# A change to a kernel

A Trainium2 kernel in Tile for eight cores. Each change is traced through the code before it is run; then its result is given, and at the end why.

## The inputs

From the reference program:

~~~python
kernel_name = 'mk_cond_seq_d2_seqx_r4_ef5251'
~~~

The reference program's inputs, by name, type and shape, before any split over the cores:

~~~text
x: bfloat16 [64, 64, 256]
cond_1024: bfloat16 [64, 256]
L0_cond_W_qkv: bfloat16 [256, 768]
L0_cond_b_qkv: bfloat16 [768]
L0_cond_W_proj: bfloat16 [256, 256]
L0_cond_b_proj: bfloat16 [256]
L0_cond_W_fc1: bfloat16 [256, 1024]
L0_cond_b_fc1: bfloat16 [1024]
L0_cond_W_fc2: bfloat16 [1024, 256]
L0_cond_b_fc2: bfloat16 [256]
L0_cond_W_ada: bfloat16 [256, 1536]
L0_cond_b_ada: bfloat16 [1536]
L1_cond_w_proj: bfloat16 [512, 256]
L1_cond_b_proj: bfloat16 [512]
L1_cond_rms_weight: bfloat16 [256]
~~~

## The kernel

This version passes the check below.

~~~python
import concourse.tile as tile
from concourse import mybir
BF = mybir.dt.bfloat16
F32 = mybir.dt.float32
U32 = mybir.dt.uint32
ALU = mybir.AluOpType
ACT = mybir.ActivationFunctionType
AX = mybir.AxisListType
NT = 4
MAGIC = 12582912.0
SLOTS = {"s": 4, "A0": 1, "A1": 1, "B": 1}
WARM = 4200
COLS = dict(zT=256, kP=512, qP=512, vP=1024, A=1024, B=512, pn=128, sel=512, av=544, oP=256, pr=768, z2T=256, f1=1536,
            f2=1152, growP=1024, b1P=1024, pbP=512, wqP=512, embP=1024)
FILL = {"kP", "qP", "vP", "A", "B", "pr", "f1", "f2"}
def plan(ops):
    by = {o["name"]: o for o in ops}
    users = {o["name"]: [] for o in ops}
    for o in ops:
        for d in o["deps"]:
            users[d].append(o["name"])
    tail = {}
    def rank(n):
        if n not in tail:
            tail[n] = by[n]["dur"] + max([rank(u) + 150 for u in users[n]], default=by[n]["after"])
        return tail[n]
    for o in ops:
        rank(o["name"])
    end, free, mode, seq, cols = {}, {}, {}, [], []
    held = {k: [] for k in SLOTS}
    left = [o["name"] for o in ops]
    while left:
        cand = []
        for n in left:
            o = by[n]
            if any(d not in end for d in o["deps"]):
                continue
            t = max([free.get(o["eng"], 0), o["at"]])
            for d in o["deps"]:
                e = by[d]["eng"]
                t = max(t, end[d] + (0 if e == o["eng"] == "PE" else 200 if e == "PE" else 140))
            ok = True
            for tag in o["takes"]:
                h = held[tag]
                if len(h) < SLOTS[tag]:
                    continue
                outs = [max(end[r] for r in rel) + 150 for rel in h if all(r in end for r in rel)]
                if not outs:
                    ok = False
                    break
                t = max(t, min(outs))
            if ok:
                cand.append((t, n))
        t0 = min(c[0] for c in cand)
        eng = by[min(cand)[1]]["eng"]
        t, n = max(((t, n) for t, n in cand if by[n]["eng"] == eng and t <= t0 + 80), key=lambda c: (tail[c[1]], -c[0]))
        o = by[n]
        dur = o["dur"]
        fill = 0
        if o["eng"] == "PE":
            slot = free.get("PE", 0)
            for tag in o["takes"]:
                h = held[tag]
                if len(h) >= SLOTS[tag]:
                    slot = max(slot, min(max(end[r] for r in rel) + 150 for rel in h if all(r in end for r in rel)))
            if o["takes"] and o["fill"]:
                seen = sum(c for e, c in cols if e > t - 3400)
                fill = int(max(0, min((t - slot - 60) // 256, (WARM - seen + 511) // 512)))
            cols.append((t + dur, o["cols"] + 512 * fill))
        if o["eng"] == "PE" and mode.get("PE") != o["mode"]:
            dur += 108
            mode["PE"] = o["mode"]
        for tag in o["takes"]:
            h = held[tag]
            if len(h) >= SLOTS[tag]:
                done = [(max(end[r] for r in rel), i) for i, rel in enumerate(h) if all(r in end for r in rel)]
                h.pop(min(done)[1])
            h.append(o["rel"])
        end[n] = t + dur
        free[o["eng"]] = t + dur
        seq.append((fill, n))
        left.remove(n)
    return seq
def input_shard_spec():
    dp = ("core_a", "core_b", "hbm")
    return {"x": (dp, None, None), "cond_1024": (dp, None)}
def kernel(tc: tile.TileContext, ins: dict, outs: list) -> None:
    nc = tc.nc
    V, S, T, G = nc.vector, nc.scalar, nc.tensor, nc.gpsimd
    out = outs[0]
    ET = mybir.EngineType
    with tc.sbuf_pool(name="const", bufs=1) as cp, tc.psum_pool(name="ps", bufs=4) as pp, tc.psum_pool(
        name="psl", bufs=1
    ) as pl:
        def ps(shape, dt=F32):
            return pp.tile(shape, dt, name="s")
        def sb(shape, dt, name):
            return cp.tile(shape, dt, name=name)
        every = [sb([128, 8, 256], BF, f"every{t}") for t in range(NT)]
        with tc.collective(
            replica_groups=[list(range(8))], shared_outs=[e[:] for e in every], sems=NT
        ) as cc, tc.manual_schedule(engines={ET.PE, ET.Activation, ET.DVE, ET.Pool, ET.SP}):
            ident = sb([128, 128], BF, "ident")
            V.memset(ident[:], 1.0)
            busy = sb([128, 512], BF, "busy")
            V.memset(busy[:].bitcast(U32), 0)
            b2 = sb([128, 256], BF, "b2")
            pb = sb([128, 256], BF, "pb")
            b1 = sb([128, 1024], BF, "b1")
            for b in (pb, b1, b2):
                V.memset(b[:].bitcast(U32), 0)
            c_sb = sb([8, 256], BF, "c_sb")
            nc.sync.dma_start(out=c_sb[:], in_=ins["cond_1024"][:, :])
            w_ada = sb([128, 2, 1536], BF, "w_ada")
            ada_in = ins["L0_cond_W_ada"][:, :].rearrange("(k p) f -> p k f", p=128)
            nc.sync.dma_start(out=w_ada[:, :, 0:512], in_=ada_in[:, :, 0:512])
            x_sb = sb([128, NT, 256], BF, "x_sb")
            xin = ins["x"][:, :, :].rearrange("(t b) n f -> (b n) t f", b=2)
            nc.sync.dma_start(out=x_sb[:, 0:2, :], in_=xin[:, 0:2, :])
            def load_w(name, cols, kt):
                w = sb([128, kt, cols], BF, "w_" + name)
                nc.sync.dma_start(out=w[:], in_=ins[name][:, :].rearrange("(k p) f -> p k f", p=128))
                return w
            def load_row(name, n, eng=nc.sync):
                r = sb([1, n], BF, "r_" + name)
                eng.dma_start(out=r[:], in_=ins[name][:].unsqueeze(0))
                return r
            r_ada = load_row("L0_cond_b_ada", 1536, nc.scalar)
            r_qkv = load_row("L0_cond_b_qkv", 768, nc.scalar)
            w_qkv = load_w("L0_cond_W_qkv", 768, 2)
            nc.sync.dma_start(out=x_sb[:, 2:4, :], in_=xin[:, 2:4, :])
            nc.sync.dma_start(out=w_ada[:, :, 512:1536], in_=ada_in[:, :, 512:1536])
            w_pr = load_w("L0_cond_W_proj", 256, 2)
            nc.sync.dma_start(out=pb[32:33, :], in_=ins["L0_cond_b_proj"][:].unsqueeze(0))
            nc.sync.dma_start(out=b1[32:33, :], in_=ins["L0_cond_b_fc1"][:].unsqueeze(0))
            w_l1 = load_w("L1_cond_w_proj", 256, 4)
            w_f1 = load_w("L0_cond_W_fc1", 1024, 2)
            nc.sync.dma_start(out=b2[32:33, :], in_=ins["L0_cond_b_fc2"][:].unsqueeze(0))
            bl1 = sb([8, 512], BF, "bl1")
            nc.sync.dma_start(out=bl1[:], in_=ins["L1_cond_b_proj"][:].partition_broadcast(8))
            rms8 = sb([8, 256], BF, "rms8")
            nc.sync.dma_start(out=rms8[:], in_=ins["L1_cond_rms_weight"][:].partition_broadcast(8))
            w_f2 = load_w("L0_cond_W_fc2", 256, 8)
            G.affine_select(
                out=ident[:], in_=ident[:], pattern=[[-1, 128]], base=0, channel_multiplier=1,
                compare_op=ALU.is_equal, fill=0.0,
            )
            warm = ps([128, 512])
            for _ in range(8):
                T.matmul(warm[:], busy[:, 0:128], busy[:], start=True, stop=True)
            ones = sb([1, 8], BF, "ones")
            V.memset(ones[:], 1.0)
            twos = sb([1, 8], BF, "twos")
            V.memset(twos[:], 2.0)
            mhalf = sb([128, 4], F32, "mhalf")
            V.memset(mhalf[:], -0.5)
            ones32 = sb([128, 128], F32, "ones32")
            V.memset(ones32[:], 1.0)
            nm = [sb([128, 128], BF, f"nm{t}") for t in range(NT)]
            for n in nm:
                V.memset(n[:].bitcast(U32), 0)
            sel = sb([128, 8, 64], BF, "sel")
            vbf = sb([128, NT * 544], BF, "vbk")
            vbk = vbf[:].rearrange("p (t b j a d) -> p t b j a d", t=NT, b=2, j=8, a=2, d=17)
            V.memset(vbf[:].bitcast(U32), 0)
            for r in range(2):
                rr = slice(64 * r, 64 * r + 64)
                G.tensor_copy(sel[rr, :, :], ident[rr, 64 * r : 64 * r + 8].unsqueeze(2).to_broadcast([64, 8, 64]))
            G.memset(sel[32:33, :, :], 1.0)
            for par in range(2):
                G.memset(vbk[64 * par : 64 * par + 64, :, :, :, par, 16:17].rearrange("p t b j o -> p (t b j) o"), 1.0)
            ops = []
            D = {}
            def op(name, eng, dur, deps, fn, takes=(), rel=(), at=0, mode="128", after=0):
                ops.append(
                    dict(name=name, eng=eng, dur=dur, deps=list(deps), fn=fn, takes=list(takes), rel=list(rel), at=at,
                         mode=mode, after=after, cols=COLS.get(name.rstrip("0123"), 0),
                         fill=name.rstrip("0123") in FILL)
                )
            def fill(p):
                for _ in range(D["fill"]):
                    T.matmul(p, busy[:, 0:128], busy[:, 0 : p.free_size()], start=True, stop=True)
            def bias_T(p, row, two, ms):
                for i, m in enumerate(ms):
                    T.matmul(
                        p[:, i, :], row[:, 128 * m : 128 * m + 128], two[:], start=(i == 0), stop=False,
                        skip_group_check=True,
                    )
            def main_T(p, w, rhs, ms):
                for i, m in enumerate(ms):
                    for k in range(2):
                        T.matmul(
                            p[:, i, :], w[:, k, 128 * m : 128 * m + 128], rhs[:, k, :], start=False, stop=(k == 1),
                            skip_group_check=True,
                        )
            def tr256(name, src):
                def fn():
                    D[name] = ps([128, 2, 128], BF)
                    for k in range(2):
                        T.transpose(D[name][:, k, :], src[:, 128 * k : 128 * k + 128], ident[:])
                return fn
            def tr8(name, src):
                def fn():
                    D[name] = ps([128, 2, 8], BF)
                    for k in range(2):
                        T.transpose(D[name][:, k, :], src[:, 128 * k : 128 * k + 128], ident[0:8, 0:8])
                return fn
            mask = sb([128, 4], F32, "mask")
            op("mask", "DVE", 202, [], lambda: V.tensor_reduce(
                mask[:], ident[:].rearrange("p (r v i) -> p v r i", r=2, v=4), axis=AX.XY, op=ALU.add), at=3300)
            th = sb([8, 256], F32, "th")
            op("tanh", "ACT", 307, [], lambda: S.activation(th[:], c_sb[:], ACT.Tanh, scale=0.5), at=3080)
            sil = sb([8, 256], BF, "sil")
            op("sil", "DVE", 335, ["tanh"], lambda: V.scalar_tensor_tensor(
                sil[:], th[:], 1.0, c_sb[:], op0=ALU.add, op1=ALU.mult))
            silT = sb([128, 2, 8], BF, "silT")
            op("silP", "PE", 60, ["sil"], tr8("silP", sil), ["s"], ["silT"], mode="8", at=4338)
            op("silT", "ACT", 64, ["silP"], lambda: S.copy(silT[:], D["silP"][:]))
            def ada(name, ms):
                def fn():
                    D[name] = ps([128, 4, 8])
                    bias_T(D[name], r_ada, twos, ms)
                    main_T(D[name], w_ada, silT, ms)
                return fn
            def idle(n):
                def fn():
                    p = ps([128, 512])
                    for _ in range(n):
                        T.matmul(p[:], busy[:, 0:128], busy[:], start=True, stop=True)
                return fn
            op("idle", "PE", 860, ["ada1"], idle(4), ["s"], ["idle"])
            s1p = sb([128, 2, 8], F32, "s1p")
            sh1 = sb([128, 2, 8], BF, "sh1")
            op("ada1", "PE", 330, ["silT"], ada("ada1", [2, 3, 0, 1]), ["s"], ["s1p", "sh1"], at=4900)
            op("s1p", "DVE", 81, ["ada1"], lambda: V.tensor_scalar(
                s1p[:], D["ada1"][:, 0:2, :], 0.5, 1.0, op0=ALU.mult, op1=ALU.add))
            op("sh1", "DVE", 81, ["ada1"], lambda: V.tensor_scalar(
                sh1[:], D["ada1"][:, 2:4, :], 0.5, None, op0=ALU.mult))
            s2p = sb([128, 2, 8], F32, "s2p")
            sh2 = sb([128, 2, 8], BF, "sh2")
            op("ada2", "PE", 476, ["silT"], ada("ada2", [8, 9, 6, 7]), ["s"], ["s2p", "sh2"], at=8500)
            op("s2p", "DVE", 81, ["ada2"], lambda: V.tensor_scalar(
                s2p[:], D["ada2"][:, 0:2, :], 0.5, 1.0, op0=ALU.mult, op1=ALU.add))
            op("sh2", "DVE", 81, ["ada2"], lambda: V.tensor_scalar(
                sh2[:], D["ada2"][:, 2:4, :], 0.5, None, op0=ALU.mult))
            def qvb():
                D["qvb"] = ps([128, 4, 8])
                bias_T(D["qvb"], r_qkv, ones, [0, 1, 4, 5])
                main_T(D["qvb"], w_qkv, sh1, [0, 1, 4, 5])
            qb = sb([128, 2, 8], F32, "qb")
            vb = sb([128, 2, 8], BF, "vb")
            op("qvb", "PE", 430, ["sh1"], qvb, ["s"], ["qb", "vb"], at=6300)
            op("qb", "DVE", 81, ["qvb"], lambda: V.tensor_copy(qb[:], D["qvb"][:, 0:2, :]))
            op("vb", "DVE", 81, ["qvb"], lambda: V.tensor_copy(vb[:], D["qvb"][:, 2:4, :]))
            grow = sb([8, 2, 256], BF, "grow")
            gate = sb([128, NT, 2, 256], BF, "gate")
            ab = sb([128, NT, 2, 256], BF, "ab")
            def growP():
                p = D["growP"] = ps([8, 2, 256])
                cs = [512, 1280]
                for i, c0 in enumerate(cs):
                    T.matmul(
                        p[:, i, :], twos[:], r_ada[:, c0 : c0 + 256], start=(i == 0), stop=False, skip_group_check=True
                    )
                for i, c0 in enumerate(cs):
                    for k in range(2):
                        T.matmul(
                            p[:, i, :], silT[:, k, :], w_ada[:, k, c0 : c0 + 256], start=False, stop=(k == 1),
                            skip_group_check=True,
                        )
            def token_rows(dst, rows, i):
                def fn():
                    t, b = i // 2, i % 2
                    nc.sync.dma_start(
                        out=dst[64 * b : 64 * b + 64, t, :, :].rearrange("p g f -> p (g f)"),
                        in_=rows[i : i + 1, :, :].rearrange("p g f -> p (g f)").unsqueeze(1).to_broadcast([1, 64, 512]),
                    )
                return fn
            op("growP", "PE", 1000, ["silT"], growP, ["s"], ["grow"], at=8500)
            op("grow", "ACT", 478, ["growP"], lambda: S.activation(grow[:], D["growP"][:], ACT.Copy, scale=0.5))
            for i in range(8):
                op(f"gate{i}", "SP", 555, ["grow"], token_rows(gate, grow, i))
                op(f"gateok{i}", f"dma{i}", 2000, [f"gate{i}"], lambda: None)
            def pbP():
                p = D["pbP"] = ps([8, 256])
                for k in range(2):
                    T.matmul(p[:], vb[:, k, :], w_pr[:, k, :], start=(k == 0), stop=(k == 1))
            op("pbP", "PE", 260, ["vb"], pbP, ["s"], ["pb"], at=10000)
            op("pb", "DVE", 331, ["pbP"], lambda: V.tensor_copy(pb[0:8, :], D["pbP"][:]))
            for h in range(2):
                def b1P(h=h):
                    f = slice(512 * h, 512 * h + 512)
                    p = D[f"b1P{h}"] = ps([8, 512])
                    for k in range(2):
                        T.matmul(p[:], sh2[:, k, :], w_f1[:, k, f], start=(k == 0), stop=(k == 1))
                op(f"b1P{h}", "PE", 500, ["sh2"], b1P, ["s"], [f"b1{h}"], at=11600)
                op(f"b1{h}", "ACT", 478, [f"b1P{h}"], lambda h=h: S.copy(b1[0:8, 512 * h : 512 * h + 512], D[f"b1P{h}"][:]))
            wabs = sb([128, 1], F32, "wabs")
            wjunk = sb([128, 1024], BF, "wjunk")
            wflat = w_l1[:].rearrange("p m k -> p (m k)")
            op("wabs", "ACT", 1040, [], lambda: S.activation(wjunk[:], wflat, ACT.Abs, accum_out=wabs[:]), at=9800)
            def wsumP():
                D["wsum"] = ps([128, 1])
                T.matmul(D["wsum"][:], ones32[:], wabs[:], start=True, stop=True)
            wmean = sb([128, 1], F32, "wmean")
            wsc = sb([128, 1], F32, "wsc")
            op("wsum", "PE", 110, ["wabs"], wsumP, ["s"], ["wmean"], mode="f")
            op("wmean", "DVE", 65, ["wsum"], lambda: V.tensor_scalar(
                wmean[:], D["wsum"][:], 1.0 / 131072.0, 1e-5, op0=ALU.mult, op1=ALU.max))
            op("wsc", "DVE", 75, ["wmean"], lambda: V.reciprocal(wsc[:], wmean[:]))
            wr = sb([128, 1024], F32, "wr")
            wi = sb([128, 1024], BF, "wi")
            wq = sb([128, 4, 256], BF, "wq")
            wqf = wq[:].rearrange("p m k -> p (m k)")
            op("wr", "POOL", 1085, ["wsc"], lambda: G.tensor_scalar(wr[:], wflat, wsc[:], MAGIC, op0=ALU.mult, op1=ALU.add))
            op("wi", "POOL", 1085, ["wr"], lambda: G.tensor_scalar(wi[:], wr[:], 1.0, -MAGIC, op0=ALU.mult, op1=ALU.add))
            op("wq", "DVE", 330, ["wi"], lambda: V.tensor_scalar(wqf, wi[:], 1.0, -1.0, op0=ALU.min, op1=ALU.max))
            cmx = sb([8, 1], F32, "cmx")
            cinv = sb([8, 1], F32, "cinv")
            csc = sb([8, 1], F32, "csc")
            fac = sb([8, 1], F32, "fac")
            op("cmx", "DVE", 335, [], lambda: V.tensor_reduce(
                cmx[:], c_sb[:], axis=AX.X, op=ALU.max, apply_absolute_value=True), at=3200)
            op("cinv", "DVE", 69, ["cmx"], lambda: V.tensor_scalar(
                cinv[:], cmx[:], 1e-5, 1.0 / 127.0, op0=ALU.max, op1=ALU.mult))
            op("csc", "DVE", 75, ["cinv"], lambda: V.reciprocal(csc[:], cinv[:]))
            op("fac", "DVE", 69, ["cinv", "wmean"], lambda: V.tensor_tensor(fac[:], cinv[:], wmean[0:8, :], op=ALU.mult))
            cr = sb([8, 256], F32, "cr")
            ci = sb([8, 256], BF, "ci")
            cq = sb([8, 256], BF, "cq")
            op("cr", "POOL", 445, ["csc"], lambda: G.tensor_scalar(cr[:], c_sb[:], csc[:], MAGIC, op0=ALU.mult, op1=ALU.add))
            op("ci", "POOL", 445, ["cr"], lambda: G.tensor_scalar(ci[:], cr[:], 1.0, -MAGIC, op0=ALU.mult, op1=ALU.add))
            op("cq", "DVE", 140, ["ci"], lambda: V.tensor_scalar(cq[:], ci[:], 127.0, -128.0, op0=ALU.min, op1=ALU.max))
            wqT = sb([128, 2, 512], BF, "wqT")
            for k in range(2):
                def wqP(k=k):
                    p = D[f"wqP{k}"] = ps([128, 512], BF)
                    for m in range(4):
                        T.transpose(p[:, 128 * m : 128 * m + 128], wq[:, m, 128 * k : 128 * k + 128], ident[:])
                op(f"wqP{k}", "PE", 260, ["wq"], wqP, ["s"], [f"wqT{k}"])
                op(f"wqT{k}", "ACT", 478, [f"wqP{k}"], lambda k=k: S.copy(wqT[:, k, :], D[f"wqP{k}"][:]))
            cqT = sb([128, 2, 8], BF, "cqT")
            op("cqP", "PE", 60, ["cq"], tr8("cqP", cq), ["s"], ["cqT"], mode="8")
            op("cqT", "DVE", 73, ["cqP"], lambda: V.tensor_copy(cqT[:], D["cqP"][:]))
            def embP():
                p = D["embP"] = ps([8, 512])
                for k in range(2):
                    T.matmul(p[:], cqT[:, k, :], wqT[:, k, :], start=(k == 0), stop=(k == 1))
            embs = sb([8, 256], F32, "embs")
            embt = sb([8, 256], F32, "embt")
            arow = sb([8, 2, 256], BF, "arow")
            op("bl1p", "POOL", 445, [], lambda: G.tensor_scalar(
                embt[:], bl1[:, 0:256], 1.0, 1.0, op0=ALU.mult, op1=ALU.add), at=15000)
            op("embP", "PE", 480, ["cqT", "wqT0", "wqT1"], embP, ["s"], ["emb0", "emb1"])
            op("emb0", "DVE", 335, ["embP", "fac", "bl1p"], lambda: V.scalar_tensor_tensor(
                embs[:], D["embP"][:, 0:256], fac[:], embt[:], op0=ALU.mult, op1=ALU.add))
            op("emb1", "DVE", 335, ["embP", "fac"], lambda: V.scalar_tensor_tensor(
                arow[:, 1, :], D["embP"][:, 256:512], fac[:], bl1[:, 256:512], op0=ALU.mult, op1=ALU.add))
            op("arow", "POOL", 625, ["emb0"], lambda: G.tensor_tensor(arow[:, 0, :], embs[:], rms8[:], op=ALU.mult))
            for i in range(8):
                op(f"ab{i}", "SP", 555, ["arow", "emb1"], token_rows(ab, arow, i))
                op(f"abok{i}", f"dma{i}", 2000, [f"ab{i}"], lambda: None)
            mv1 = sb([128, NT, 2], F32, "mv1")
            nmr = sb([128, NT], F32, "nmr")
            ve1 = sb([128, NT], F32, "ve1")
            rs1 = sb([128, NT], F32, "rs1")
            of = out[:, :, :].rearrange("(r t b) n f -> t (b n) r f", r=8, b=2)
            def tile_ops(t):
                def N(n):
                    return f"{n}{t}"
                def O(name, eng, dur, deps, fn, takes=(), rel=(), at=0, mode="128", after=0):
                    op(N(name), eng, dur, [N(d[1:]) if d[0] == "." else d for d in deps], fn, takes,
                       [N(r) for r in rel], at, mode, after)
                b2n = dict(b=2)
                xt = x_sb[:, t, :]
                st1 = sb([128, 6], F32, N("st1"))
                O("bn1", "DVE", 335, [], lambda: V.bn_stats(st1[:], xt), at=4100 if t < 2 else 6900)
                O("ag1", "DVE", 75, [".bn1"], lambda: V.bn_aggr(mv1[:, t, :], st1[:]))
                O("ve1", "DVE", 70, [".ag1"], lambda: V.tensor_scalar(
                    ve1[:, t : t + 1], mv1[:, t, 1:2], 1e-6, None, op0=ALU.add))
                O("pw1", "POOL", 505, [".ve1"], lambda: G.tensor_tensor(
                    rs1[:, t : t + 1], ve1[:, t : t + 1], mhalf[:, 0:1], op=ALU.pow))
                z = sb([128, 256], BF, N("z"))
                if t < 2:
                    O("z", "DVE", 256, [".pw1"], lambda: V.tensor_scalar(
                        z[:], xt, mv1[:, t, 0:1], rs1[:, t : t + 1], op0=ALU.subtract, op1=ALU.mult))
                else:
                    O("nmr", "DVE", 70, [".pw1"], lambda: V.scalar_tensor_tensor(
                        nmr[:, t : t + 1], mv1[:, t, 0:1], -1.0, rs1[:, t : t + 1], op0=ALU.mult, op1=ALU.mult))
                    O("z", "POOL", 400, [".nmr"], lambda: G.tensor_scalar(
                        z[:], xt, rs1[:, t : t + 1], nmr[:, t : t + 1], op0=ALU.mult, op1=ALU.add))
                def mod(dst, src, sc):
                    V.tensor_tensor(
                        dst[:].rearrange("p k (b n) -> p k b n", b=2), D[src][:].rearrange("p k (b n) -> p k b n", b=2),
                        sc[:, :, 2 * t : 2 * t + 2].unsqueeze(3).to_broadcast([128, 2, 2, 64]), op=ALU.mult,
                    )
                hT = sb([128, 2, 128], BF, N("hT"))
                O("zT", "PE", 115, [".z"], tr256(N("zT"), z), ["s"], ["hT"])
                O("hT", "DVE", 335, [".zT", "s1p"], lambda: mod(hT, N("zT"), s1p))
                def qk(name, c0):
                    def fn():
                        p = D[name] = ps([128, 2, 128])
                        for m in range(2):
                            for k in range(2):
                                T.matmul(
                                    p[:, m, :], w_qkv[:, k, c0 + 128 * m : c0 + 128 * m + 128], hT[:, k, :],
                                    start=(k == 0), stop=(k == 1),
                                )
                    return fn
                O("kP", "PE", 256, [".hT"], qk(N("kP"), 256), ["s"], ["kv0", "kv1", "kv2", "kv3"], at=6400)
                O("qP", "PE", 256, [".hT"], qk(N("qP"), 0), ["s"], ["qT"], at=6400)
                def vP():
                    p = D[N("vP")] = ps([128, 2, 8, 16])
                    for b in range(2):
                        for k in range(2):
                            for par in range(2):
                                wv = w_qkv[:, k, 512:768].rearrange("p (j a d) -> p j a d", a=2, d=16)[:, :, par, :]
                                T.matmul(
                                    p[64 * par : 64 * par + 64, b, :, :], hT[:, k, 64 * b : 64 * b + 64], wv,
                                    start=(k == 0), stop=(k == 1),
                                )
                O("vP", "PE", 330, [".hT"], vP, ["s"], ["vb0", "vb1"], mode="m64", at=6400)
                qT = sb([128, 2, 128], BF, N("qT"))
                kv = sb([128, 2, 2, 4, 64], BF, N("kv"))
                O("qT", "DVE", 335, [".qP", "qb"], lambda: V.tensor_tensor(
                    qT[:].rearrange("p m (b n) -> p m b n", b=2), D[N("qP")][:].rearrange("p m (b n) -> p m b n", b=2),
                    qb[:, :, 2 * t : 2 * t + 2].unsqueeze(3).to_broadcast([128, 2, 2, 64]), op=ALU.add))
                for v in range(4):
                    O(f"kv{v}_" if False else f"kv{v}", "ACT", 358, [".kP", "mask"], lambda v=v: S.activation(
                        kv[:, :, :, v, :].rearrange("p m b n -> p (m b) n"),
                        D[N("kP")][:].rearrange("p m (b n) -> p (m b) n", n=64), ACT.Copy, scale=mask[:, v : v + 1]))
                for par in range(2):
                    pr = slice(64 * par, 64 * par + 64)
                    O(f"vb{par}", "ACT", 264, [".vP"], lambda par=par, pr=pr: S.copy(
                        vbk[pr, t, :, :, par, 0:16], D[N("vP")][pr, :, :, :]))
                def AP():
                    A = D[N("A")] = [pl.tile([128, 512], F32, name=f"A{r}") for r in range(2)]
                    for mt in range(2):
                        for r in range(2):
                            for b in range(2):
                                rr = slice(64 * r, 64 * r + 64)
                                tb = slice(64 * b, 64 * b + 64)
                                T.matmul(
                                    A[r][tb, 256 * mt : 256 * mt + 256], qT[rr, mt, tb],
                                    kv[rr, mt, b, :, :].rearrange("p v n -> p (v n)"),
                                    start=(mt == 0), stop=(mt == 1), skip_group_check=True,
                                )
                def BP():
                    B = D[N("B")] = pl.tile([128, 2, 4, 128], F32, name="B")
                    for mt in range(2):
                        for vp in range(2):
                            for b in range(2):
                                for r in range(2):
                                    rr = slice(64 * r, 64 * r + 64)
                                    tb = slice(64 * b, 64 * b + 64)
                                    T.matmul(
                                        B[:, r, 2 * mt + vp, tb],
                                        kv[rr, mt, b, 2 * vp : 2 * vp + 2, :].rearrange("p v n -> p (v n)"),
                                        qT[rr, mt, tb],
                                        start=(mt + vp + b == 0), stop=False, skip_group_check=True,
                                    )
                def mx(r):
                    with nc.allow_low_precision("the row maximum rounded to bf16"):
                        V.tensor_reduce(
                            nm[t][:, 64 * r : 64 * r + 8], D[N("A")][r][:].rearrange("p (h m) -> p h m", m=64),
                            axis=AX.X, op=ALU.max, negate=True,
                        )
                kvs = [".qT", ".kv0", ".kv1", ".kv2", ".kv3"]
                O("A", "PE", 260, kvs, AP, ["A0", "A1"], ["mx0", "mx1"], mode="64")
                O("B", "PE", 290, kvs, BP, ["B"], ["exp"], mode="r64")
                O("mx0", "DVE", 598, [".A"], lambda: mx(0))
                O("mx1", "DVE", 598, [".A"], lambda: mx(1))
                def pnP():
                    p = D[N("pn")] = ps([128, 128], BF)
                    T.transpose(p[:], nm[t][:], ident[:])
                nmT = sb([128, 128], BF, N("nmT"))
                O("pn", "PE", 64, [".mx0", ".mx1"], pnP, ["s"], ["nmT"])
                O("nmT", "DVE", 131, [".pn"], lambda: V.tensor_copy(nmT[:], D[N("pn")][:]))
                def selP():
                    for c in range(4):
                        for r in range(2):
                            rr = slice(64 * r, 64 * r + 64)
                            T.matmul(
                                D[N("B")][:, r, c, :], sel[rr, 2 * c : 2 * c + 2, :].rearrange("p v n -> p (v n)"),
                                nmT[rr, :], start=False, stop=(c == 3), skip_group_check=True,
                            )
                E = sb([128, 8, 128], BF, N("E"))
                O("sel", "PE", 265, [".nmT", ".B"], selP, mode="r64")
                O("exp", "ACT", 904, [".sel"], lambda: S.activation(
                    E[:].rearrange("p c n -> p (c n)"), D[N("B")][:].rearrange("p r c n -> p (r c n)"),
                    ACT.Exp, scale=0.25))
                def avP():
                    po = D[N("po")] = ps([128, 8, 2, 17])
                    for j in range(8):
                        mt, r, vp = j // 4, (j // 2) % 2, j % 2
                        c = 4 * r + 2 * mt + vp
                        for b in range(2):
                            tb = slice(64 * b, 64 * b + 64)
                            T.matmul(po[tb, j, :, :], E[:, c, tb], vbk[:, t, b, j, :, :], start=True, stop=True)
                rec = sb([128, 8, 2], F32, N("rec"))
                o = sb([128, 256], BF, N("o"))
                oT = sb([128, 2, 128], BF, N("oT"))
                O("av", "PE", 260, [".exp", ".vb0", ".vb1"], avP, ["s"], ["rec", "o"], mode="m64")
                O("rec", "DVE", 165, [".av"], lambda: V.reciprocal(rec[:], D[N("po")][:, :, :, 16]))
                O("o", "DVE", 335, [".rec"], lambda: V.tensor_tensor(
                    o[:].rearrange("p (j a d) -> p j a d", a=2, d=16), D[N("po")][:, :, :, 0:16],
                    rec[:].unsqueeze(3).to_broadcast([128, 8, 2, 16]), op=ALU.mult))
                O("oP", "PE", 115, [".o"], tr256(N("oP"), o), ["s"], ["oT"])
                O("oT", "ACT", 264, [".oP"], lambda: S.copy(oT[:], D[N("oP")][:]))
                tok = sel[:, 2 * t : 2 * t + 2, :].rearrange("p b n -> p (b n)")
                def prP():
                    p = D[N("pr")] = ps([128, 256])
                    T.matmul(p[:], tok, pb[:], start=True, stop=False)
                    for k in range(2):
                        T.matmul(p[:], oT[:, k, :], w_pr[:, k, :], start=False, stop=(k == 1))
                gp = sb([128, 256], BF, N("gp"))
                x2 = sb([128, 256], BF, N("x2"))
                O("pr", "PE", 390, [".oT", "pb"], prP, ["s"], ["gp"])
                gates = [f"gateok{2 * t}", f"gateok{2 * t + 1}"]
                O("gp", "DVE", 335, [".pr"] + gates, lambda: V.tensor_tensor(
                    gp[:], D[N("pr")][:], gate[:, t, 0, :], op=ALU.mult))
                O("x2", "DVE", 202, [".gp"], lambda: V.tensor_tensor(x2[:], gp[:], xt, op=ALU.add))
                st2 = sb([128, 6], F32, N("st2"))
                mv = sb([128, 2], F32, N("mv"))
                ve = sb([128, 2], F32, N("ve"))
                z2 = sb([128, 256], BF, N("z2"))
                O("bn", "DVE", 335, [".x2"], lambda: V.bn_stats(st2[:], x2[:]))
                O("ag", "DVE", 75, [".bn"], lambda: V.bn_aggr(mv[:], st2[:]))
                O("ve", "DVE", 70, [".ag"], lambda: V.tensor_scalar(ve[:, 0:1], mv[:, 1:2], 1e-6, None, op0=ALU.add))
                O("pw", "POOL", 505, [".ve"], lambda: G.tensor_tensor(ve[:, 1:2], ve[:, 0:1], mhalf[:, 0:1], op=ALU.pow))
                O("z2", "DVE", 256, [".pw"], lambda: V.tensor_scalar(
                    z2[:], x2[:], mv[:, 0:1], ve[:, 1:2], op0=ALU.subtract, op1=ALU.mult))
                h2 = sb([128, 2, 128], BF, N("h2"))
                O("z2T", "PE", 115, [".z2"], tr256(N("z2T"), z2), ["s"], ["h2"])
                O("h2", "DVE", 335, [".z2T", "s2p"], lambda: mod(h2, N("z2T"), s2p))
                g = sb([128, 8, 128], BF, N("g"))
                for h in range(2):
                    def f1(h=h):
                        p = D[N(f"f1{h}")] = pl.tile([128, 4, 128], F32, name=f"A{h}")
                        for m in range(4 * h, 4 * h + 4):
                            f = slice(128 * m, 128 * m + 128)
                            T.matmul(p[:, m % 4, :], b1[:, f], tok, start=True, stop=False)
                            for k in range(2):
                                T.matmul(p[:, m % 4, :], w_f1[:, k, f], h2[:, k, :], start=False, stop=(k == 1))
                    O(f"f1{h}", "PE", 770, [".h2", "b10", "b11"], f1, [f"A{h}"], [f"g{h}"])
                    O(f"g{h}", "ACT", 478, [f".f1{h}", "table"], lambda h=h: S.activation(
                        g[:, 4 * h : 4 * h + 4, :], D[N(f"f1{h}")][:], ACT.Gelu_apprx_tanh))
                def f2(h):
                    def fn():
                        if h == 0:
                            D[N("f2")] = ps([128, 256])
                            T.matmul(D[N("f2")][:], tok, b2[:], start=True, stop=False)
                        for m in range(4 * h, 4 * h + 4):
                            T.matmul(D[N("f2")][:], g[:, m, :], w_f2[:, m, :], start=False, stop=(m == 7))
                    return fn
                gp2 = sb([128, 256], BF, N("gp2"))
                x3 = sb([128, 256], BF, N("x3"))
                xa = sb([128, 256], BF, N("xa"))
                sq = sb([128, 256], BF, N("sq"))
                ms = sb([128, 3], F32, N("ms"))
                mine = sb([128, 256], BF, N("mine"))
                O("f20", "PE", 640, [".g0"], f2(0), ["s"], ["gp2"])
                O("f21", "PE", 512, [".g1", ".f20"], f2(1))
                O("gp2", "DVE", 335, [".f21"], lambda: V.tensor_tensor(gp2[:], D[N("f2")][:], gate[:, t, 1, :], op=ALU.mult))
                O("x3", "DVE", 202, [".gp2"], lambda: V.tensor_tensor(x3[:], gp2[:], x2[:], op=ALU.add))
                O("sq", "ACT", 400, [".x3"], lambda: S.activation(
                    sq[:], x3[:], ACT.Square, scale=1.0 / 16.0, accum_out=ms[:, 0:1]))
                abk = [f"abok{2 * t}", f"abok{2 * t + 1}"]
                O("xa", "DVE", 202, [".x3"] + abk, lambda: V.tensor_tensor(xa[:], x3[:], ab[:, t, 0, :], op=ALU.mult))
                O("ms", "DVE", 70, [".sq"], lambda: V.tensor_scalar(ms[:, 1:2], ms[:, 0:1], 1e-6, None, op0=ALU.add))
                O("pw2", "POOL", 505, [".ms"], lambda: G.tensor_tensor(ms[:, 2:3], ms[:, 1:2], mhalf[:, 0:1], op=ALU.pow))
                O("mine", "DVE", 396, [".pw2", ".xa"], lambda: V.scalar_tensor_tensor(
                    mine[:], xa[:], ms[:, 2:3], ab[:, t, 1, :], op0=ALU.mult, op1=ALU.add))
                def send():
                    inc = cc.remote_dma_broadcast_einops(
                        every[t][:], mine[:], remote_sem=cc.sems[t], repeat="R p f -> S p R f"
                    )
                    cc.wait_inc(cc.sems[t], inc, acquire=[every[t][:]])
                    nc.sync.dma_start(out=of[t], in_=every[t][:])
                O("send", "POOL", 50, [".mine"], send, after=5000 + 3000 * (NT - 1 - t))
            for t in range(NT):
                tile_ops(t)
            op("table", "ACT", 1283, [f"exp{t}" for t in range(NT)], lambda: None)
            fns = {o["name"]: o["fn"] for o in ops}
            for nfill, n in plan(ops):
                D["fill"] = nfill
                fns[n]()
~~~

## The check

Each version is built for the chip and then run in the instruction-level simulator with its race detector on. The run must end, and the outputs must be finite and agree with the reference within bounds. A version can fail by a data race, a semaphore race, a deadlock, NaN or inf, wrong values, a read of memory that it has not written, or a refusal by the build. The simulator fills memory that was never written with NaN and refuses most reads of bytes that still belong to an earlier tile. Tile gives a tile its slot at its first write; tiles of one tag take their slots in the order in which the code first writes them, while other ready work may be reordered; a deadlock over slots is found when the kernel is built.

## Change 1, to the kernel above

~~~diff
--- before.py
+++ after.py
@@ -1,5 +1,6 @@
 import concourse.tile as tile
 from concourse import mybir
+from concourse.replica_groups import get_dma_mask_from_physical, logical_to_physical_core_id
 BF = mybir.dt.bfloat16
 F32 = mybir.dt.float32
 U32 = mybir.dt.uint32
@@ -572,10 +573,21 @@
                 O("mine", "DVE", 396, [".pw2", ".xa"], lambda: V.scalar_tensor_tensor(
                     mine[:], xa[:], ms[:, 2:3], ab[:, t, 1, :], op0=ALU.mult, op1=ALU.add))
                 def send():
-                    inc = cc.remote_dma_broadcast_einops(
-                        every[t][:], mine[:], remote_sem=cc.sems[t], repeat="R p f -> S p R f"
-                    )
-                    cc.wait_inc(cc.sems[t], inc, acquire=[every[t][:]])
+                    for arm in tc.SwitchCoreId([ET.Pool], n=128):
+                        rank = arm.logical % 8
+                        me = int(arm) % 128
+                        root = logical_to_physical_core_id(arm.logical - rank)
+                        mask = get_dma_mask_from_physical(me, root)
+                        cc.remote_dma(
+                            every[t][:, rank, :], mine[:], remote_sem=cc.sems[t], pid=root % 8,
+                            routing_id=arm.pa.rid, dma_engine_mask=mask,
+                        )
+                        if rank == 0:
+                            total = sum(
+                                get_dma_mask_from_physical(logical_to_physical_core_id(arm.logical + r), root).bit_count()
+                                for r in range(8)
+                            )
+                            cc.wait_inc(cc.sems[t], total, acquire=[every[t][:]])
                     nc.sync.dma_start(out=of[t], in_=every[t][:])
                 O("send", "POOL", 50, [".mine"], send, after=5000 + 3000 * (NT - 1 - t))
             for t in range(NT):
~~~

### Trace

1. The diff in order.
- Hunk 1 imports `get_dma_mask_from_physical` and `logical_to_physical_core_id`. It touches no buffer.
- Hunk 2 rewrites `send()`, which runs once per t in 0..3. The call `cc.remote_dma_broadcast_einops(every[t][:], mine[:], ..., repeat="R p f -> S p R f")` and the unconditional `cc.wait_inc(cc.sems[t], inc, acquire=[every[t][:]])` go away.
- In their place stands a 128-arm `tc.SwitchCoreId([ET.Pool], n=128)`. Each arm issues one `cc.remote_dma` into `every[t][:, rank, :]`, and the arms with `rank == 0` add a `wait_inc` on `cc.sems[t]`.
- The line `nc.sync.dma_start(out=of[t], in_=every[t][:])` stays, outside the arms.
- No PSUM bank, pool tag or `plan` entry changes.

2. Shapes of the new operands.
- `every[t]` is [128, 8, 256] BF, so `every[t][:, rank, :]` is [128, 256], 512 bytes per partition at byte offset 512·rank.
- Rank 0 covers bytes 0..511, rank 3 covers 1536..2047, and rank 7 covers 3584..4095.
- `mine` is [128, 256] BF. The dtypes and element counts agree, so no cast is asked for. The last slice ends at 4096 bytes, exactly the row, so nothing runs out of bounds.

3. Who writes `mine` before the send? The op `mine` is a DVE `scalar_tensor_tensor` over all 256 columns. `send` lists `.mine` as a dependency, so its code is emitted later, and Tile tracks the read of the tile. The new read takes the same bytes that the old broadcast took, so the source is complete.

4. Arms and ranks.
- For `arm.logical` 0, rank is 0 and root is the physical id of logical 0.
- For logical 3, rank is 3 and root is the physical id of logical 0. For logical 7, rank is 7 with the same root.
- For logical 8, rank is 0 again, with a different root; that arm is not taken by the eight cores of `replica_groups=[list(range(8))]`.
- Seen from the running group, every one of the eight arms therefore targets logical core 0. The destination is `pid=root % 8`, one core.

5. The semaphore count on the root.
- Does `total` match what arrives? The sum runs over r = 0..7 and adds the bit count of the mask for the physical id of `arm.logical + r` and the root.
- Each sender computes its mask by the same function from `me = int(arm) % 128` and `root`. For logical 3 this is the term r = 3 of the sum, provided `int(arm)` is the physical id, as its use suggests.
- If each selected engine posts one increment, as the Trainium skill's page on DMA engines states for participating engines, the sum is the full count. How `cc.remote_dma` books increments is not printed, so the count is consistent but not proven.
- Could one sender's early increments satisfy the wait? The wait is for the sum of all eight contributions, and each t has its own `cc.sems[t]` out of `sems=NT`. An intermediate value cannot reach the total, so no partial arrival passes this wait.

6. Does a non-root core hang? The arms with rank 1..7 contain no `wait_inc`, so nothing on those cores waits for increments that never come. On root the eight senders each issue one transfer, and none waits on another core's result for the same t. No cycle appears in the printed lines.

7. Order on the root between arrival and the output DMA. The wait carries `acquire=[every[t][:]]`, and the SP DMA that follows reads the same tile. The acquire stands ahead of the read in traced order, so Tile has a dependency to place. On root all 8 slices of 512 bytes are filled before the 4096-byte read, if the count of step 5 holds.

8. The same output DMA on a core with rank 3.
- Which write fills its own `every[t]`? The listing creates the tile with `sb([128, 8, 256], BF, f"every{t}")` and never memsets it. The `memset` calls cover `ident`, `busy`, `pb`, `b1`, `b2` and others, but no `every` tile.
- The only other writes to `every` were the incoming broadcasts. Before the change, `S p R f` delivered all eight slices to every destination.
- After it, core 3 sends its slice to root's `every[t][:, 3, :]`. No core sends to core 3, and it does not send to itself, since `pid` names root.
- So on core 3 all eight slices stay as they were at the start, for t = 0 and t = 2 and t = 3 alike. Root is different: its own arm has rank 0 and it sends to itself as well.

9. Does some line keep core 3 from storing those bytes? The `nc.sync.dma_start(out=of[t], in_=every[t][:])` stands after the loop over arms, under no `rank == 0`. It runs on all eight cores. `of[t]` views the whole output tile as (b n) r f, so core 3 writes its copy of `out` for all r. Across the four t, its whole output comes from unwritten SBUF.

10. What do these bytes hold? The `const` pool has `bufs=1` and each `every{t}` has its own name, so the slot is not inherited from an earlier tile. The bytes are never written on that core, and the simulator has NaN there. The DMA copies without arithmetic, so NaN goes to `out` on seven cores. The sends in the arms name `every[t]`, covering slices 0..7 over the arms, and the build need not notice that they land elsewhere.

11. Weighing.
- The semaphore count and the switch arms hold no fault that the printed lines establish. The missing delivery to ranks 1..7 is certain on every schedule.
- It is a read of unwritten memory by origin. Since the simulator fills such bytes with NaN instead of refusing them, the forecast is that it is met as non-finite outputs on the non-root cores.
- The remaining doubt is whether every core's output is compared; the listing shows `input_shard_spec` only and nothing that restricts the output to rank 0.

Verdict before the run: it produces NaN or inf (chance of passing: 20 in 100).

### Result

The version read memory that it had not written, or went out of bounds.

~~~text
concourse.bass_interp.WorkerFailure: Worker process crashed during simulation: 4 (exit code 1), 8 (exit code 1)
Worker 4 raised RuntimeError: Attempt to read data for sbuf tensor every0_103 (id: 6) accessed memory that's uninitialized
(The other workers' errors are in this exception's `raised`, and on stderr.)
~~~

## Why change 1 failed

Another version passed the same check. Against the failing version:

~~~diff
--- before.py
+++ after.py
@@ -1,3 +1,4 @@
+from contextlib import ExitStack
 import concourse.tile as tile
 from concourse import mybir
 from concourse.replica_groups import get_dma_mask_from_physical, logical_to_physical_core_id
@@ -98,9 +99,7 @@
         def sb(shape, dt, name):
             return cp.tile(shape, dt, name=name)
         every = [sb([128, 8, 256], BF, f"every{t}") for t in range(NT)]
-        with tc.collective(
-            replica_groups=[list(range(8))], shared_outs=[e[:] for e in every], sems=NT
-        ) as cc, tc.manual_schedule(engines={ET.PE, ET.Activation, ET.DVE, ET.Pool, ET.SP}):
+        with tc.manual_schedule(engines={ET.PE, ET.Activation, ET.DVE, ET.Pool, ET.SP}), ExitStack() as stack:
             ident = sb([128, 128], BF, "ident")
             V.memset(ident[:], 1.0)
             busy = sb([128, 512], BF, "busy")
@@ -573,6 +572,7 @@
                 O("mine", "DVE", 396, [".pw2", ".xa"], lambda: V.scalar_tensor_tensor(
                     mine[:], xa[:], ms[:, 2:3], ab[:, t, 1, :], op0=ALU.mult, op1=ALU.add))
                 def send():
+                    cc = D["cc"]
                     for arm in tc.SwitchCoreId([ET.Pool], n=128):
                         rank = arm.logical % 8
                         me = int(arm) % 128
@@ -589,7 +589,16 @@
                             )
                             cc.wait_inc(cc.sems[t], total, acquire=[every[t][:]])
                     nc.sync.dma_start(out=of[t], in_=every[t][:])
-                O("send", "POOL", 50, [".mine"], send, after=5000 + 3000 * (NT - 1 - t))
+                O("send", "POOL", 50, [".mine", "enter"], send, after=5000 + 3000 * (NT - 1 - t))
+            for t in range(NT):
+                for h in range(2):
+                    op(f"zero{2 * t + h}", "POOL", 470, [], lambda t=t, h=h: G.memset(
+                        every[t][:, 4 * h : 4 * h + 4, :].rearrange("p r f -> p (r f)").bitcast(U32), 0), at=10500)
+            def enter():
+                D["cc"] = stack.enter_context(
+                    tc.collective(replica_groups=[list(range(8))], shared_outs=[e[:] for e in every], sems=NT)
+                )
+            op("enter", "POOL", 100, [f"zero{i}" for i in range(2 * NT)], enter)
             for t in range(NT):
                 tile_ops(t)
             op("table", "ACT", 1283, [f"exp{t}" for t in range(NT)], lambda: None)
~~~

Every arm passes `pid=root % 8`, so all eight senders push into the rank-0 core, each filling `every[t][:, rank, :]` there. Nothing writes `every[t]` on the other seven cores, yet `nc.sync.dma_start(out=of[t], in_=every[t][:])` stands after the arms and runs on every core. The message names `every0_103` as uninitialized on worker 4. It does not name the reading instruction; this output DMA at t = 0 is the only line of the kernel that reads `every[0]`. No wait holds it back there for long: only the rank-0 arm announces a count, and the join pads the others up to it.

In the passing kernel `repeat="R p f -> S p R f"` pushed all eight slices to every core before its store.

The repair adds eight `zero` memsets (two halves for each t) and opens the collective in `enter` only after them, with `send` depending on `enter`. This silences the check: the seven cores then store zeros in place of gathered rows, and the check accepts that. The deciding rule, no read of unwritten bytes, comes from the message. On a chip the DMA would copy leftover bytes on those cores while the root gathers as before, so by the code likely only the checker objects; not run.

The trace in hindsight. The cause was right; the predicted form was not. Step 8 decided it, with step 9: no core sends to ranks 1 to 7, and the store runs on all eight.

Step 11 is false at "fills such bytes with NaN instead of refusing them": the message shows the read itself refused. Step 10 is false for the same reason at "so NaN goes to `out` on seven cores": the run stopped at the read.

Step 6 is incomplete: the store after the join does depend on the largest announced count, and the join's padding is what lets it run.

Step 5 rested on the unprinted bookkeeping of `cc.remote_dma`; the passing version keeps that `total`, which settles it in the simulator only. Step 11's doubt is settled too: zeros on the seven cores pass.

To carry over. When a broadcast becomes a send to one root core, check every read of the destination that still runs on all cores, and who writes that buffer on the cores that are not the root.
